# A change to a kernel

A Trainium2 kernel in raw Bass. Each change is traced through the code before it is run; then its result is given, and at the end why.

## The kernel

This version passes the check below. Parts that the changes do not touch are left out, as marked.

~~~python
from contextlib import ExitStack
import concourse.bass as bass
from concourse import mybir
P = 128
ALU = mybir.AluOpType
ACT = mybir.ActivationFunctionType
AX_X = mybir.AxisListType.X
F32 = mybir.dt.float32
F32R = mybir.dt.float32r
F16 = mybir.dt.float16
BF16 = mybir.dt.bfloat16
I32 = mybir.dt.int32
def build_xattn_moe(nc, x, ctx_in, wq, bq, wk, bk, wv, bv, wg, bg, w1, b1, w2, b2, out):
    NB, S, D = x.shape
    NE, _, F = w1.shape
    HEADS = 16
    HD = D // HEADS
    DC = D // P
    FC = F // P
    HC = HEADS // DC
    GH = 4
    NG = HEADS // GH
    VW = 32
    U = 4
    NU = NB // U
    N = NB * S
    TPE = N // P
# ... lines 28 to 33 stand in the diff
    assert S == P and NU >= 2 and NE == 8
    assert HD in (4, 16, 64)
    x_v = x.rearrange("b s d -> s b d")
    out_rows = out.rearrange("b s d -> (b s) d")
    w1_v = w1.rearrange("e (c p) f -> e p c f", p=P)
    w2_v = w2.rearrange("e (c p) d -> e p c d", p=P)
    table = nc.dram_tensor("token_table", [N, ROW], F32).ap()
    table_v = table.rearrange("(b s) d -> b s d", s=S)
    with ExitStack() as stack:
        def sb(name, shape, dt=F32):
            return stack.enter_context(nc.sbuf_tensor(name, shape, dt))
        def sem(name):
            return stack.enter_context(nc.semaphore(name))
        ident = sb("ident", [P, P])
        head_mask = sb("head_mask", [P, HC])
# ... lines 49 to 52 left out
        earlier = sb("earlier", [P, P], BF16)
# ... lines 54 to 57 left out
        iota_i = sb("iota_i", [P, P], I32)
        codes_i = sb("codes_i", [P, U, NE], I32)
        tok_i = sb("tok_i", [P, NB], I32)
# ... lines 61 to 69 left out
        QB = (NE + 1) * FC
# ... lines 71 to 81 left out
        xnT = sb("xnT", [P, DC, P])
# ... lines 83 to 120 left out
        rank_i = sb("rank_i", [P, TOPK, U], I32)
        tile_i = sb("tile_i", [P, TOPK, U], I32)
        slot_i = sb("slot_i", [P, TOPK, U], I32)
        slot_f = sb("slot_f", [P, TOPK, U])
        col_f = sb("col_f", [P, TOPK, U])
        hot_s = sb("hot_s", [P, TOPK * U, P], F16)
        hot_c = sb("hot_c", [P, TOPK * U, P], F16)
        ids = sb("ids", [P, NE * TPE])
        ids_f = sb("ids_f", [P, NE * TPE])
        ids_get = sb("ids_get", [P, NE * TPE], I32)
        ids_put = sb("ids_put", [P, NE * TPE], I32)
        early_get = sb("early_get", [P, 2, 2], I32)
        cw_early = sb("cw_early", [P, 2, NE])
        row_limit = sb("row_limit", [P, 2])
        cnt_i = sb("cnt_i", [P, 2, NE + 1], I32)
        items = sb("items", [P, NE + 1], I32)
# ... lines 137 to 142 stand in the diff
        w1_raw = [sb(f"w1_raw{i}", [P, DC, F]) for i in range(2)]
        w2_raw = [sb(f"w2_raw{i}", [P, FC, D]) for i in range(2)]
        w1_hi = [sb(f"w1_hi{i}", [P, DC, F], F32R) for i in range(2)]
        w2_hi = [sb(f"w2_hi{i}", [P, FC, D], F32R) for i in range(2)]
        w1_lo = [sb(f"w1_lo{i}", [P, DC, F], F32R) for i in range(2)]
        w2_lo = [sb(f"w2_lo{i}", [P, FC, D], F32R) for i in range(2)]
        get_idx = sb("get_idx", [P, 2], I32)
        put_idx = sb("put_idx", [P, 2], I32)
        rows0 = sb("rows0", [P, ROW])
        rows1 = sb("rows1", [P, ROW])
        rows = [rows0, rows1]
        cw_next = sb("cw_next", [P, 2, NE])
        cw_now = sb("cw_now", [P, 2, NE])
        xT_hi = sb("xT_hi", [P, DC, ITEM], F32R)
        xT_lo = sb("xT_lo", [P, DC, ITEM], F32R)
        act_table = sb("act_table", [P, 1])
        act_out = sb("act_out", [P, 1])
        bias_now = [sb(f"bias_now{i}", [P, FC]) for i in range(2)]
        h_chunk = sb("h_chunk", [P, 4, ITEM])
        hT_hi = sb("hT_hi", [P, FC, ITEM], F32R)
        hT_lo = sb("hT_lo", [P, FC, ITEM], F32R)
        b2w = sb("b2w", [P, 2, D])
        yw0 = sb("yw0", [P, D])
        yw1 = sb("yw1", [P, D])
        yw = [yw0, yw1]
        ps = stack.enter_context(nc.psum_tensor("ps", [P, 8, 512], F32))
        PT, OB = 4, 6
        B_NM, B_O, B_X2, B_R = 0, 1, 2, 3
        B_XT, B_VK, B_PV, B_Q = 4, 5, 6, 7
        LG = D
        RK = LG + U * NE
        IDS = 512 - NE * TPE
# ... lines 175 to 180 stand in the diff
        ctx_s = [sem(f"ctx{i}_loaded") for i in range(U)]
        wq_in = sem("query_weights_loaded")
        wk_in = sem("key_weights_loaded")
        wv_in = sem("value_router_weights_loaded")
        small_in = sem("bias_rows_loaded")
        bcast_in = sem("broadcast_biases_loaded")
        b2_in = sem("b2_loaded")
        consts = sem("constants_built")
        pool_step = sem("pool_step")
        bias_ps = sem("biases_transposed")
        dve_step = sem("dve_step")
        stats_done = sem("ln1_stats_done")
        rstd_done = sem("ln1_rstd_done")
        keys_ready = sem("key_mask_and_bias_built")
        rows_ready = sem("row_picks_built")
# ... lines 196 to 241 left out
        cnt_ps = sem("counts_in_psum")
        gets_listed = sem("rows_to_gather_listed")
        lists = sem("lists_ready")
        w1_in = [sem("ffn_w1_0_loaded"), sem("ffn_w1_1_loaded")]
        w2_in = [sem("ffn_w2_0_loaded"), sem("ffn_w2_1_loaded")]
        first_h_ps = sem("first_item_hidden_in_psum")
        first_h_act = sem("first_item_gelu_done")
        idx_s = sem("gather_indices_copied")
        gat = sem("rows_gathered")
        xt_ps = sem("item_transposed")
        xt_sb = sem("item_in_sbuf")
        h_ps = sem("hidden_in_psum")
        h_act = sem("hidden_gelu_done")
        hi_s = sem("weights_high_quarters_done")
        lo1_done = sem("w1_low_part_done")
# ... lines 257 to 262 stand in the diff
        y_ps = sem("y_in_psum")
        b2w_s = sem("weighted_bias_done")
        y1_s = sem("second_half_of_y_scaled")
        y_s = sem("y_scaled")
        cw_moved = sem("cw_moved")
        put_s = [sem("first_half_rows_added"), sem("second_half_rows_added")]
        put_q = sem("put_indices_copied")
        block = stack.enter_context(nc.Block())
        wait_registers = {}
        def wait_alone(eng, signal, value):
            if not isinstance(value, int):
                if eng.engine not in wait_registers:
                    wait_registers[eng.engine] = eng.alloc_register(f"wait_value_{len(wait_registers)}")
                eng.reg_mov(wait_registers[eng.engine], value)
                value = wait_registers[eng.engine]
            eng.wait_ge(consts, 1)
            eng.wait_ge(signal, value)
        def groups(eng, body):
            body(0, False)
            with eng.Fori(1, NU - 1) as q:
# ... lines 283 to 285 left out
        def _(sp):
# ... lines 287 to 296 left out
            for par in (1, 0):
                sp.dma_start(w1_raw[par][:], w1_v[par]).then_inc(w1_in[par], 16)
# ... lines 299 to 318 left out
                    if u == 3 and not last and not (isinstance(q, int) and q == 0):
                        store_cw(q - 1)
            groups(sp, body)
            store_cw(NU - 1)
            def load_w1(e, par):
                sp.dma_start(w1_raw[par][:], w1_v[bass.ds(e, 1)].rearrange("o p c f -> (o p) c f")
                             ).then_inc(w1_in[par], 16)
            def load_w2(e, par):
                sp.dma_start(w2_raw[par][:], w2_v[bass.ds(e, 1)].rearrange("o p c d -> (o p) c d")
                             ).then_inc(w2_in[par], 16)
            sp.wait_ge(first_h_ps, FC)
            load_w1(2, 0)
            sp.wait_ge(y_ps, 1)
            load_w2(2, 0)
            sp.wait_ge(x1_out, NB * 16)
# ... lines 334 to 352 stand in the diff
                sp.reg_add(done, done, n)
            total = sp.snap(done)
            for half in range(2):
                wait_alone(sp, put_s[half], (total + 1) * 16)
        @block.tensor
        def _(pe):
            def rank_group(q):
                pe.wait_ge(pick_s, q + 1)
                rk = ps[:, B_R, RK:RK + U * NE]
                pk = picked[:].rearrange("p u e -> p (u e)")
                pe.matmul(rk, earlier[:], pk, start=True, stop=False)
                for d in range(1, U):
                    pe.matmul(rk[:, d * NE:], ones_bf[:], pk[:, :(U - d) * NE], start=False, stop=False)
                for u in range(U):
                    m = pe.matmul(rk[:, u * NE:(u + 1) * NE], ones_bf[:], run[:], start=False, stop=(u == U - 1))
# ... lines 368 to 401 left out
            def project_q(b):
                pe.wait_ge(tx_sb, b + 1)
                for j in range(DC):
                    for c in range(DC):
                        m = pe.matmul(ps[:, B_Q, j * P:(j + 1) * P], wq_sb[:, c, j * P:(j + 1) * P],
                                      xnT[:, c, :], start=(c == 0), stop=(c == DC - 1))
# ... lines 408 to 535 left out
            g = pe.alloc_register("pe_item")
            pe.reg_mov(g, 2)
            chunks = pe.alloc_register("pe_chunks")
            pe.reg_mov(chunks, 0)
            pairs = pe.alloc_register("pe_pairs")
            pe.reg_mov(pairs, 0)
            def turn_item(k):
                pe.wait_ge(gat, k * 32)
                pe.wait_ge(xt_sb, k)
                for half in range(2):
                    for c in range(DC):
                        m = pe.transpose(ps[:, OB, c * ITEM + half * P:c * ITEM + (half + 1) * P],
                                         rows[half][:, c * P:(c + 1) * P], ident[:])
                m.then_inc(xt_ps, 1)
            second_half = pe.alloc_register("pe_second_half")
            def first_product(par, k, hc):
                pe.wait_ge(xt_hi, k)
                for f in range(FC):
                    if f >= 4:
                        pe.wait_ge(h_act, hc + f - 3)
                    hidden = ps[:, HB[f % 4], 0:ITEM]
                    w_hi, w_lo = (w[par][:, :, f * P:(f + 1) * P] for w in (w1_hi, w1_lo))
                    for c in range(DC):
                        pe.matmul(hidden, w_hi[:, c, :], xT_hi[:, c, :], start=(c == 0), stop=False)
                        pe.matmul(hidden, w_lo[:, c, :], xT_hi[:, c, :], start=False, stop=False)
                    if f == 0:
                        pe.wait_ge(xt_sb, k + 1)
# ... lines 563 to 568 stand in the diff
                    if f % 2 == 0:
                        pe.wait_ge(h_sb, hp + f // 2 + 3)
                    h_hi_f, h_lo_f = (h[:, f, half * P:(half + 1) * P] for h in (hT_hi, hT_lo))
                    m = pe.matmul(y, h_lo_f, w2_hi[par][:, f, :], start=(f == 0), stop=False)
                    if f == 0 and half == 0:
                        m.then_inc(y1_ps, 1)
                    pe.matmul(y, h_hi_f, w2_lo[par][:, f, :], start=False, stop=False)
                    m = pe.matmul(y, h_hi_f, w2_hi[par][:, f, :], start=False, stop=(f == FC - 1))
                return m
            def first_item():
                pe.wait_ge(xt_hi, 1)
                pe.wait_ge(w1_in[0], 16)
                pe.wait_ge(w2_in[0], 16)
                for f in range(FC):
                    if f == 5:
# ... lines 584 to 586 left out
                    for c in range(DC):
                        m = pe.matmul(ps[:, HB[f % 4], 0:ITEM], w1_raw[0][:, c, f * P:(f + 1) * P], x_raw[:, c, :],
                                      start=(c == 0), stop=(c == DC - 1))
                    m.then_inc(first_h_ps, 1)
                turn_item(2)
                counts()
                for f in range(FC):
                    if f == 3:
                        place_ids(NU)
                    pe.wait_ge(first_h_act, f + 1)
                    for half, signal in ((1, y1_ps), (0, y_ps)):
                        m = pe.matmul(ps[:, PT + half, 0:D], h_raw[:, f, half * P:(half + 1) * P], w2_raw[0][:, f, :],
                                      start=(f == 0), stop=(f == FC - 1))
                        if f == FC - 1:
                            m.then_inc(signal, 1)
# ... lines 602 to 616 stand in the diff
                pe.reg_add(pairs, pairs, FC // 2)
            pe.wait_ge(lg_read, NB - 1)
            pe.wait_ge(o_sb, NB)
            pe.wait_ge(o_read, NB)
            turn_item(1)
            turn_x2(NB - 1)
            pe.wait_ge(xn2T_sb, NB)
            logits(NB - 1, U - 1)
            first_item()
            pe.wait_ge(lo1_done, 1)
            item(1, 1, may_be_half=False)
            pe.wait_ge(lists, 1)
# ... lines 629 to 640 stand in the diff
            act.dma_start(bias_rows[NE * FC:QB, :], b1[0].rearrange("(f p) -> f p", p=P)).then_inc(small_in, 16)
            act.dma_start(bias_rows[QB:QB + DC, :], bq.rearrange("(c p) -> c p", p=P)).then_inc(small_in, 16)
            act.dma_start(bias_rows[QB + DC:NBR, :], bk.rearrange("(c p) -> c p", p=P)).then_inc(small_in, 16)
            act.wait_ge(table_s, 1)
            act.activation(act_out[:], act_table[:], ACT.Exp)
            act.dma_start(wv_sb[:], wv.rearrange("(c p) n -> p c n", p=P)).then_inc(wv_in, 16)
            act.dma_start(wg_sb[:], wg.rearrange("(c p) n -> p c n", p=P)).then_inc(wv_in, 16)
            def copy_xT(b):
                act.wait_ge(tx_ps, b + 1)
                if not (isinstance(b, int) and b == 0):
                    act.wait_ge(q_ps, b)
                act.copy(xnT[:], ps[:, B_XT, 0:D].rearrange("p (c n) -> p c n", c=DC)).then_inc(tx_sb, 1)
            def normalise(b, par):
                early = isinstance(b, int) and b < 2 * U
                act.wait_ge(rstd_done, [i for i, end in enumerate(ln1_ends) if end > b][0] if early else NU + 1)
# ... lines 656 to 660 left out
            def copy_v(b, par):
                if not (isinstance(b, int) and b < 2):
                    act.wait_ge(pv_s, b - 1)
                act.copy(v_ext[par][:, :, 0:HD], ps[:, B_VK, 0:D].rearrange("p (h n) -> p h n", h=HEADS)
# ... lines 665 to 671 left out
            def copy_maxT(b):
                act.wait_ge(nmT_ps, b + 1)
                act.copy(negmaxT[:], ps[:, B_NM, 0:P]).then_inc(nmT_sb, 1)
            def copy_x2T(b):
# ... lines 676 to 678 left out
                act.copy(xn2T[:], ps[:, B_X2, 0:D].rearrange("p (c n) -> p c n", c=DC)).then_inc(xn2T_sb, 1)
            def round_quarters(par, quarters, loads=16):
                for j in quarters:
                    if j % 2 == 0:
                        act.wait_ge((w1_in if j < 2 else w2_in)[par], loads)
                    hi, raw = (w1_hi, w1_raw) if j < 2 else (w2_hi, w2_raw)
                    part = slice(0, DC // 2) if j == 0 else slice(DC // 2, DC) if j == 1 else \
                        slice(0, FC // 2) if j == 2 else slice(FC // 2, FC)
                    act.copy(hi[par][:, part, :], raw[par][:, part, :]).then_inc(hi_s, 1)
# ... lines 688 to 695 left out
            def body(q, last):
                for u in range(U):
# ... lines 698 to 717 left out
                    act.copy(oT_sb[:], ps[:, B_PV, :].rearrange("p (g n) -> p g n", g=NG)).then_inc(o_sb, 1)
# ... lines 719 to 743 left out
            act.copy(x_raw, ps[:, OB, :].rearrange("p (c n) -> p c n", c=DC)).then_inc(xt_hi, 1)
# ... lines 745 to 749 left out
            for f in range(FC):
                act.wait_ge(first_h_ps, f + 1)
                act.activation(h_raw[:, f, :], ps[:, HB[f % 4], 0:ITEM], ACT.Gelu_apprx_tanh,
                               bias=bias_now[0][:, f:f + 1]).then_inc(first_h_act, 1)
            act.wait_ge(xt_ps, 2)
            act.copy(xT_hi[:], ps[:, OB, :].rearrange("p (c n) -> p c n", c=DC)).then_inc(xt_hi, 1)
            act.wait_ge(cw_moved, 1)
            for half in range(2):
                m = act.activation(b2w[:, half, :], b2_bc[:, 0, :], ACT.Copy, scale=cw_early[:, half, 0:1])
            m.then_inc(b2w_s, 1)
            g = act.alloc_register("act_chunks")
            act.reg_mov(g, 0)
            def gelu_item(e, par, loads=None):
                k = act.snap(item_no)
                c = act.snap(g)
                for f in range(FC):
                    act.wait_ge(h_ps, c + f + 1)
                    if f % 2 == 0:
                        act.wait_ge(h_sb, act.snap(p) + f // 2 + 1)
# ... lines 769 to 775 stand in the diff
                wait_alone(act, y_s, k + 1)
                for half in range(2):
                    m = act.activation(b2w[:, half, :], b2_bc[:, bass.ds(e, 1), :].rearrange("p o d -> p (o d)"),
                                       ACT.Copy, scale=cw_now[:, half, bass.ds(e, 1)])
                m.then_inc(b2w_s, 1)
                if loads is not None:
                    round_quarters(1 - par, range(2, 4), loads)
                act.reg_add(item_no, item_no, 1)
                act.reg_add(g, g, FC)
                act.reg_add(p, p, FC // 2)
            def expert(e, pair, par):
                n = act.value_load(more_items[0:1, bass.ds(e, 1)], min_val=1, max_val=N // ITEM - 1)
                act.wait_ge(bias_s, e + 1)
                gelu_item(e, par, (pair + par + 1) * 16)
                with act.Fori(0, n) as _i:
                    gelu_item(e, par)
            p = act.alloc_register("act_pairs")
            act.reg_mov(p, 0)
            item_no = act.alloc_register("act_item")
            act.reg_mov(item_no, 2)
# ... lines 796 to 798 left out
            n = act.value_load(left_items[0:1, 1:2], min_val=1, max_val=N // ITEM - 1)
            with act.Fori(0, n) as _i:
                gelu_item(1, 1)
            with act.Fori(1, NE // 2) as pair:
                for par in range(2):
                    expert(pair * 2 + par, pair, par)
            n = act.value_load(left_items[0:1, NE:NE + 1], min_val=1, max_val=N // ITEM - 1)
            act.wait_ge(bias_s, NE + 1)
            with act.Fori(0, n) as _i:
                gelu_item(0, 0)
        @block.vector
        def _(dve):
# ... lines 811 to 815 left out
            def did(m):
                step[0] += 1
                m.then_inc(dve_step, 1)
# ... lines 819 to 823 left out
            def ln1_stats(part):
# ... lines 825 to 831 left out
                dve.tensor_scalar(vare[:, first:end, :], mv[:, first:end, 1:2], 1e-5, None, ALU.add
                                  ).then_inc(stats_done, 1)
            def copy_q(b, par):
                dve.wait_ge(q_ps, b + 1)
                dve.tensor_tensor(qT[par][:], ps[:, B_Q, 0:D].rearrange("p (c n) -> p c n", c=DC),
                                  bias_cols[:, QB:QB + DC].unsqueeze(2).to_broadcast([P, DC, P]),
                                  ALU.add).then_inc(q_sb, 1)
# ... lines 839 to 890 left out
            def low_quarter(e, par, j):
                dve.wait_ge(hi_s, e * 4 + j + 1)
                lo, hi, raw, signal = (w1_lo, w1_hi, w1_raw, lo1_done) if j < 2 else (w2_lo, w2_hi, w2_raw, lo2_done)
                part = slice(0, DC // 2) if j == 0 else slice(DC // 2, DC) if j == 1 else \
                    slice(0, FC // 2) if j == 2 else slice(FC // 2, FC)
                m = dve.tensor_tensor(lo[par][:, part, :], raw[par][:, part, :], hi[par][:, part, :].bitcast(F32),
                                      ALU.subtract)
                if j % 2 == 1:
                    m.then_inc(signal, 1)
            def residual(b, u, initial, meanwhile):
# ... lines 901 to 904 left out
                dve.tensor_tensor(att[:].rearrange("p (h n) -> p h n", h=HEADS), o_v[:, :, 0:HD],
                                  inv_sum[:].unsqueeze(2).to_broadcast([P, HEADS, HD]), ALU.mult).then_inc(o_read, 1)
# ... lines 907 to 909 left out
                dve.tensor_tensor(x1[:], att[:], x_all[:, bass.ds(b, 1), :].rearrange("p o d -> p (o d)"),
                                  ALU.add).then_inc(x1_s, 1)
# ... lines 912 to 916 left out
                dve.tensor_scalar(vare2[:], mv2[:, 1:2], 1e-5, None, ALU.add).then_inc(var2_s, 1)
# ... lines 918 to 922 left out
                dve.tensor_scalar(xn2[:], x1[:], mv2[:, 0:1], rstd2[:], ALU.subtract, ALU.mult).then_inc(xn2_s, 1)
            def read_logits(b, u):
                dve.wait_ge(lg_ps, b + 1)
                dve.tensor_tensor(lg[:, u, :], ps[:, B_R, LG + u * NE:LG + (u + 1) * NE], bg_bc[:], ALU.add
# ... lines 927 to 952 left out
            def route_shift(q):
                dve.wait_ge(lg_read, (q + 1) * U)
                largest(0, lg)
                dve.tensor_tensor(lgs[:], lg[:], bc(biggest[:, 0, :]), ALU.subtract).then_inc(lg_s, 1)
                did(dve.tensor_tensor(eq[:], lg[:], bc(biggest[:, 0, :]), ALU.is_equal))
            def route_mask():
                did(dve.scalar_tensor_tensor(lgm[:], onehot[:, 0], -1e30, lg[:], ALU.mult, ALU.add))
# ... lines 960 to 962 left out
            def route_pick(q):
                dve.wait_ge(rank_ps, q + 1)
                did(dve.tensor_copy(run[:], picks[:]))
                did(dve.tensor_tensor(picked[:], onehot[:, 0], onehot[:, 1], ALU.add))
                settle()
                did(dve.tensor_tensor(pick_sums[:, 0], picked[:, 0], picked[:, 1], ALU.add))
                dve.tensor_tensor(pick_sums[:, 1], picked[:, 2], picked[:, 3], ALU.add).then_inc(pick_s, 1)
                dve.wait_ge(pick_s, q + 1)
            def route_terms(q):
                dve.wait_ge(ex_s, q + 1)
                did(dve.tensor_reduce(ex_sum[:], ex[:], AX_X, ALU.add))
                for k in range(TOPK):
                    did(dve.tensor_tensor(oht[:, k], onehot[:, k], ex[:], ALU.mult))
                settle()
            def route_sums(signal=None):
                did(dve.tensor_reduce(top[:], oht[:], AX_X, ALU.add))
                did(dve.tensor_tensor(pick_sums[:, 0], pick_sums[:, 0], pick_sums[:, 1], ALU.add))
                settle()
                m = dve.tensor_tensor(picks[:], run[:], pick_sums[:, 0], ALU.add)
# ... lines 982 to 985 left out
                did(dve.tensor_tensor(den[:], top[:, 0, :], top[:, 1, :], ALU.add))
                settle()
            def fill_first_items():
                dve.wait_ge(tot_ps, 1)
                dve.wait_ge(totals_s, 1)
                for half in range(2):
                    did(dve.scalar_tensor_tensor(picks[:, 0:2], ps[:, B_R, TOT:TOT + 2], row_limit[:, half:half + 1],
                                                 picks[:, 0:2], ALU.is_lt, ALU.add))
                    settle()
            def list_first_items():
                dve.wait_ge(ids_s, NU)
                dve.tensor_scalar(early_get[:], ids[:].rearrange("p (e t) -> p e t", e=NE)[:, 0:2, 0:2], -1.0, 0.0,
                                  ALU.add, ALU.max).then_inc(early_s, 1)
            def route_inverse():
                did(dve.scalar_tensor_tensor(den[:], ex_sum[:], 1e-8, den[:], ALU.mult, ALU.add))
# ... lines 1001 to 1003 left out
            def route_ranks(q):
                dve.wait_ge(rank_ps, q + 2)
                rk = ps[:, B_R, RK:RK + U * NE].rearrange("p (u e) -> p u e", u=U)
                for k in range(TOPK):
                    m = dve.tensor_tensor(ohr[:, k], onehot[:, k], rk, ALU.mult)
                m.then_inc(rank_read, 1)
                dve.wait_ge(rank_read, q + 1)
            def route_weights(q):
                did(dve.tensor_tensor(wtop[:], top[:], inv_den[:].unsqueeze(1).to_broadcast([P, TOPK, U]), ALU.mult))
                settle()
                did(dve.tensor_tensor(flat(ohw[:]), flat(onehot[:]), experts(wtop[:]), ALU.mult))
                settle()
                dve.wait_ge(cw_out, (q + 1) * 16)
                dve.tensor_tensor(cw[:], ohw[:, 0], ohw[:, 1], ALU.add).then_inc(cw_s, 1)
            def route_places():
                did(dve.tensor_reduce(rank[:], ohr[:], AX_X, ALU.add))
# ... lines 1020 to 1026 left out
            def route_columns():
                did(dve.tensor_copy(slot_f[:], slot_i[:]))
                did(dve.scalar_tensor_tensor(col_f[:], code[:], -float(TPE), tile_i[:], ALU.mult, ALU.add))
# ... lines 1030 to 1033 left out
            def first_of_equals(k):
                settle()
                did(dve.tensor_tensor(eq[:], eq[:], codes[:], ALU.mult))
# ... lines 1037 to 1041 left out
            def one_hots(q, k):
                for u in range(U):
                    dve.tensor_scalar(hot_s[:, k * U + u, :], iota_s[:], slot_f[:, k, u:u + 1], None, ALU.is_equal)
                    m = dve.tensor_scalar(hot_c[:, k * U + u, :], iota_c[:], col_f[:, k, u:u + 1],
                                          tok1[:, bass.ds(q * U + u, 1)], ALU.is_equal, ALU.mult)
                if k == TOPK - 1:
                    m.then_inc(hot_done, 1)
            def route_add(q):
# ... lines 1050 to 1052 left out
                dve.tensor_tensor(ids[:], ids[:], ps[:, B_R, IDS:512], ALU.add).then_inc(ids_s, 1)
# ... lines 1054 to 1061 left out
            dve.memset(cw[:], 0.0).then_inc(cw_out, 16)
            dve.memset(cw_next[:], 0.0).then_inc(xt_sb, 2)
            did(dve.memset(cw_now[:], 0.0))
            dve.memset(yw[1][:], 0.0).then_inc(y1_s, 2)
            dve.memset(yw[0][:], 0.0).then_inc(y_s, 2)
            dve.memset(h_chunk[:, 0, 0:1], 0.0).then_inc(h_sb, 2)
            settle()
            for par in range(2):
                dve.memset(v_ext[par][:, :, HD:HD + 1], 1.0).then_inc(v_set, 1)
            dve.wait_ge(x_in[0], 16)
            ln1_stats(0)
            dve.wait_ge(consts, 1)
            did(dve.tensor_reduce(pair_mask[:], head_mask[:].rearrange("p (i r) -> p r i", r=2), AX_X, ALU.max))
            did(dve.tensor_reduce(is_row[:], ident[:].rearrange("p (i r) -> p r i", i=NG)[:, 0:GH, :], AX_X, ALU.max))
            for half in range(2):
# ... lines 1077 to 1088 stand in the diff
            dve.tensor_copy(pick_row[:], is_row[:].unsqueeze(2).to_broadcast([P, GH, P])).then_inc(rows_ready, 1)
            dve.wait_ge(x_in[1], 16)
            ln1_stats(1)
            copy_q(0, 0)
            row_max(0)
            copy_q(1, 1)
            dve.wait_ge(x_in[2], 16)
            ln1_stats(2)
            dve.wait_ge(bcast_in, 32)
            first_steps = step[0]
            counts = []
            def counted(q, last):
                body(q, last)
                counts.append(step[0])
            groups(dve, counted)
# ... lines 1104 to 1108 left out
            def split_item(k):
                dve.wait_ge(xt_hi, k)
                dve.tensor_tensor(xT_lo[:], ps[:, OB, :].rearrange("p (c n) -> p c n", c=DC),
                                  xT_hi[:].bitcast(F32), ALU.subtract).then_inc(xt_sb, 1)
# ... lines 1113 to 1122 left out
            did(dve.tensor_reduce(rank[:], ohr[:], AX_X, ALU.add))
            did(dve.scalar_tensor_tensor(den[:], ex_sum[:], 1e-8, den[:], ALU.mult, ALU.add))
            settle()
            did(dve.tensor_copy(rank_i[:], rank[:]))
            did(dve.reciprocal(inv_den[:], den[:]))
            settle()
            did(dve.tensor_scalar(tile_i[:], rank_i[:], 7, None, ALU.arith_shift_right))
            did(dve.tensor_scalar(slot_i[:], rank_i[:], P - 1, None, ALU.bitwise_and))
            route_weights(last)
            route_columns()
            dve.wait_ge(cnt_ps, 1)
            for i, size in enumerate((P, ITEM)):
                did(dve.tensor_scalar(cnt_i[:, i], ps[:, B_R, CNT:CNT + NE + 1], float(size - 1), 0.0, ALU.add, ALU.max))
            for k in range(TOPK):
                one_hots(last, k)
            settle()
            did(dve.tensor_scalar(tiles_of[:], cnt_i[:, 0], P.bit_length() - 1, None, ALU.arith_shift_right))
            did(dve.tensor_scalar(cnt_i[:, 1], cnt_i[:, 1], ITEM.bit_length() - 1, None, ALU.arith_shift_right))
            settle()
# ... lines 1142 to 1152 stand in the diff
            dve.wait_ge(ids_s, NU + 1)
            dve.tensor_scalar(ids_get[:], ids[:], -1.0, 0.0, ALU.add, ALU.max).then_inc(gets_listed, 1)
            did(dve.tensor_scalar(ids_f[:], ids[:], 0.0, float(SKIP), ALU.is_equal, ALU.mult))
            dve.wait_ge(gets_listed, 1)
            settle()
            dve.scalar_tensor_tensor(ids_put[:], ids[:], -1.0, ids_f[:], ALU.add, ALU.add).then_inc(lists, 1)
            def scale_half(half, k, weight):
                dve.wait_ge((y_ps, y1_ps)[half], k)
                dve.wait_ge(put_s[half], k * 16)
                dve.scalar_tensor_tensor(yw[half][:], ps[:, PT + half, 0:D], weight, b2w[:, half, :],
                                         ALU.mult, ALU.add).then_inc((y_s, y1_s)[half], 1)
            dve.wait_ge(b2w_s, 1)
            for half in (1, 0):
                scale_half(half, 1, cw_early[:, half, 0:1])
            g = dve.alloc_register("dve_item")
            dve.reg_mov(g, 2)
            pairs = dve.alloc_register("dve_pairs")
            dve.reg_mov(pairs, 0)
            def item(e, next_par=None):
                k = dve.snap(g)
                hp = dve.snap(pairs)
                dve.wait_ge(xt_sb, k + 1)
                dve.wait_ge(y_s, k + 1)
                dve.tensor_copy(cw_now[:], cw_next[:]).then_inc(cw_moved, 1)
                for j in range(FC // 2):
                    two = slice(j * 2, j * 2 + 2)
                    raw = h_chunk[:, j % 2 * 2:j % 2 * 2 + 2, :]
                    dve.wait_ge(h_act, (hp + j) * 2 + 2)
                    dve.tensor_copy(hT_hi[:, two, :], raw).then_inc(h_hi, 1)
                    dve.wait_ge(h_hi, hp + j + 1)
                    dve.tensor_tensor(hT_lo[:, two, :], raw, hT_hi[:, two, :].bitcast(F32), ALU.subtract
                                      ).then_inc(h_sb, 1)
                dve.wait_ge(cw_moved, k)
                take_weights(k + 1)
                split_item(k + 1)
                if next_par is not None:
                    for j in range(2):
                        low_quarter(e, next_par, j)
                dve.wait_ge(b2w_s, k)
                scale_half(1, k, cw_now[:, 1, bass.ds(e, 1)])
                if next_par is not None:
                    low_quarter(e, next_par, 2)
                scale_half(0, k, cw_now[:, 0, bass.ds(e, 1)])
                if next_par is not None:
                    low_quarter(e, next_par, 3)
                dve.reg_add(g, g, 1)
                dve.reg_add(pairs, pairs, FC // 2)
            def take_bias(e, par):
                dve.tensor_copy(bias_now[par][:], bias_cols[:, bass.ds(e * FC, FC)]).then_inc(bias_s, 1)
            def expert(e, par):
                n = dve.value_load(more_items[0:1, bass.ds(e, 1)], min_val=1, max_val=N // ITEM - 1)
                take_bias(e + 1, 1 - par)
                item(e, 1 - par)
                with dve.Fori(0, n) as _i:
                    item(e)
            dve.wait_ge(lists, 1)
            take_bias(2, 0)
            item(1, 0)
            n = dve.value_load(left_items[0:1, 1:2], min_val=1, max_val=N // ITEM - 1)
            with dve.Fori(0, n) as _i:
                item(1)
            with dve.Fori(1, NE // 2) as pair:
                for par in range(2):
                    expert(pair * 2 + par, par)
            n = dve.value_load(left_items[0:1, NE:NE + 1], min_val=1, max_val=N // ITEM - 1)
            with dve.Fori(0, n) as _i:
                item(0)
        @block.gpsimd
        def _(pool):
            n = [0]
            def did(m):
                n[0] += 1
                m.then_inc(pool_step, 1)
# ... lines 1226 to 1245 left out
            did(pool.tensor_scalar(iota_c[:], iota_s[:], -float(NE * TPE), None, ALU.add))
# ... lines 1247 to 1250 left out
            def ln1_rstd(part):
# ... lines 1252 to 1256 left out
                did(pool.tensor_tensor(shift[:, first:end, :], mv[:, first:end, 0:1], rstd[:, first:end, :],
                                       ALU.mult))
                settle()
                pool.tensor_scalar(shift[:, first:end, :], shift[:, first:end, :], -1.0, None, ALU.mult
                                   ).then_inc(rstd_done, 1)
            def add_value_bias(b, par):
                pool.wait_ge(v_sb, b + 1)
                v = v_ext[par][:, :, 0:HD]
                pool.tensor_tensor(v, v, bv_bc[:].rearrange("p (h n) -> p h n", h=HEADS), ALU.add).then_inc(vb_s, 1)
# ... lines 1266 to 1284 left out
            def add_rows(half):
                pool.indirect_dma_start(out_rows, bass.IndirectOffsetOnAxis(put_idx[:, half:half + 1], 0),
                                        yw[half][:], None, bounds_check=N - 1, oob_is_err=False,
                                        compute_op=ALU.add).then_inc(put_s[half], 16)
# ... lines 1289 to 1296 left out
            pool.wait_ge(y_s, 2)
# ... lines 1298 to 1305 left out
            pool.wait_ge(xt_hi, 1)
# ... lines 1307 to 1311 left out
            g = pool.alloc_register("pool_item")
            pool.reg_mov(g, 3)
            col_of_put = pool.alloc_register("pool_column_of_put")
            col_of_next = pool.alloc_register("pool_column_of_next_put")
            pool.reg_mov(col_of_put, 0)
            pool.reg_mov(col_of_next, TPE)
            def put_rows(k):
                for half in range(2):
                    wait_alone(pool, put_s[half], (k - 2) * 16)
                pool.tensor_copy(put_idx[:], ids_put[:, bass.ds(pool.snap(col_of_put), 2)]).then_inc(put_q, 1)
                wait_alone(pool, put_q, k - 2)
                wait_alone(pool, y1_s, k)
                add_rows(1)
                wait_alone(pool, y_s, k)
                add_rows(0)
                pool.reg_mov(col_of_put, col_of_next)
            def next_rows(k, col):
                wait_alone(pool, xt_sb, k)
# ... lines 1330 to 1353 stand in the diff
            put_rows(k)
            put_rows(k + 1)
            wait_alone(pool, gat, k * 32)
_INS = ["x", "ctx_1024", "L0_xattn_wq", "L0_xattn_bq", "L0_xattn_wk", "L0_xattn_bk", "L0_xattn_wv", "L0_xattn_bv",
        "L0_ffn_Wg", "L0_ffn_bg", "L0_ffn_W1", "L0_ffn_b1", "L0_ffn_W2", "L0_ffn_b2"]
def kernel(**inputs):
    import numpy as _np
    import concourse.bacc as _bacc
    from concourse import mybir as _mybir
    from concourse.bass_utils import run_bass_kernel_spmd as _run
    nc = _bacc.Bacc("TRN2", target_bir_lowering=False, num_devices=1)
    arrays, args = {}, []
    for name in _INS:
        a = _np.asarray(inputs[name])
        if name[-2:] in ("wq", "bq", "wk", "bk"):
# ... lines 1369 to 1379 left out
~~~

## The check

Each version is built for the chip and then run in the instruction-level simulator with its race detector on. The run must end, and the outputs must be finite and agree with the reference within bounds. A version can fail by a data race, a semaphore race, a deadlock, NaN or inf, wrong values, a read of memory that it has not written, or a refusal by the build. The simulator fills memory that was never written with NaN and refuses most reads of bytes that still belong to an earlier tile.

## Change 1, to the kernel above

~~~diff
--- before.py
+++ after.py
@@ -28,6 +28,7 @@
     ITEM = 2 * P
     ROW = D + NE
     SKIP = 2 * N
+    PLAN = 64
     SCALE = 1.0 / HD ** 0.5
     TOPK = 2
     ln1_ends = [0, 1] + list(range(U, NB + 1, U))
@@ -137,6 +138,7 @@
         more_items = sb("more_items", [P, NE + 1], I32)
         tiles_of = sb("tiles_of", [P, NE + 1], I32)
         last_full = sb("last_full", [P, NE + 1], I32)
+        plan_base = sb("plan_base", [P, NE + 1], I32)
         taken = sb("taken", [P, NE + 1], I32)
         left_items = sb("left_items", [P, NE + 1], I32)
         pe_plan = sb("pe_plan", [P, NE + 1], I32)
@@ -175,6 +177,7 @@
         TOT = RK + U * NE
         CNT = TOT + NE
         HB = [B_NM, B_O, B_X2, B_Q]
+        x_half = xnT
         x_raw = oT_sb[:].rearrange("p g n -> p (g n)").rearrange("p (c n) -> p c n", c=DC)
         h_raw = pT[:].rearrange("p g j n -> p (g j n)").rearrange("p (f n) -> p f n", f=FC)
         x_in = [sem("x_of_batch_0_loaded"), sem("x_of_group_0_loaded"), sem("other_x_loaded")]
@@ -257,6 +260,7 @@
         lo2_done = sem("w2_low_part_done")
         bias_s = sem("expert_bias_copied")
         xt_hi = sem("item_high_part_done")
+        half_s = sem("item_first_half_copied")
         h_hi = sem("hidden_high_parts_done")
         h_sb = sem("hidden_pairs_split")
         y1_ps = sem("second_half_of_y_in_psum")
@@ -334,19 +338,21 @@
             sp.wait_ge(xn2_out, NB * 16)
             sp.wait_ge(cw_out, (NU + 1) * 16)
             sp.wait_ge(gat, 96)
-            with sp.Fori(0, NE // 2 - 2) as pair:
-                for i in range(2):
-                    sp.wait_ge(lo1_done, pair * 2 + (i + 1))
-                    load_w1(pair * 2 + (i + 3), 1 - i)
-                    sp.wait_ge(lo2_done, pair * 2 + (i + 1))
-                    load_w2(pair * 2 + (i + 3), 1 - i)
-            for i in range(2):
-                sp.wait_ge(lo1_done, NE - 3 + i)
-                load_w1((NE - 1 + i) % NE, 1 - i)
-                sp.wait_ge(lo2_done, NE - 3 + i)
-                load_w2((NE - 1 + i) % NE, 1 - i)
+            sp.wait_ge(lo2_done, 1)
+            load_w2(3, 1)
             sp.wait_ge(lists, 1)
             done = sp.alloc_register("sp_items_done")
+            sp.reg_mov(done, 3)
+            for phase in range(1, NE - 1):
+                wait_alone(sp, y1_ps, sp.snap(done))
+                load_w1((phase + 2) % NE, phase % 2)
+                if phase < NE - 2:
+                    sp.wait_ge(lo2_done, phase + 1)
+                    load_w2((phase + 3) % NE, (phase + 1) % 2)
+                n = sp.value_load(left_items[0:1, phase:phase + 1], min_val=1, max_val=N // ITEM)
+                sp.reg_add(done, done, n)
+                if phase == 1:
+                    sp.reg_add(done, done, 1)
             sp.reg_mov(done, 0)
             for e in range(NE):
                 n = sp.value_load(items[0:1, e:e + 1], min_val=2, max_val=N // ITEM)
@@ -563,6 +569,15 @@
                     for c in range(DC):
                         m = pe.matmul(hidden, w_hi[:, c, :], xT_lo[:, c, :], start=False, stop=(c == DC - 1))
                     m.then_inc(h_ps, 1)
+            def first_product_of_half(par, k, hc):
+                pe.wait_ge(half_s, k - 2)
+                for f in range(FC):
+                    if f >= 4:
+                        pe.wait_ge(h_act, hc + f - 3)
+                    for c in range(DC):
+                        m = pe.matmul(ps[:, HB[f % 4], 0:P], w1_raw[par][:, c, f * P:(f + 1) * P], x_half[:, c, :],
+                                      start=(c == 0), stop=(c == DC - 1))
+                    m.then_inc(h_ps, 1)
             def second_product(par, half, hp):
                 y = ps[:, PT + half, 0:D]
                 for f in range(FC):
@@ -602,15 +617,23 @@
             def item(phase, par, may_be_half=True):
                 k = pe.snap(g)
                 hp = pe.snap(pairs)
-                first_product(par, k, pe.snap(chunks))
-                turn_item(k + 1)
-                pe.wait_ge(lo2_done, phase)
-                pe.wait_ge(y_s, k + 1)
+                hc = pe.snap(chunks)
+                def ahead_of_second():
+                    turn_item(k + 1)
+                    pe.wait_ge(lo2_done, phase)
+                    pe.wait_ge(y_s, k + 1)
+                def whole():
+                    first_product(par, k, hc)
+                    ahead_of_second()
+                    second_product(par, 1, hp)
                 if may_be_half:
                     with pe.If_ne(second_half, 0):
-                        second_product(par, 1, hp)
+                        whole()
+                    with pe.Else():
+                        first_product_of_half(par, k, hc)
+                        ahead_of_second()
                 else:
-                    second_product(par, 1, hp)
+                    whole()
                 second_product(par, 0, hp).then_inc(y_ps, 1)
                 pe.reg_add(g, g, 1)
                 pe.reg_add(chunks, chunks, FC)
@@ -629,12 +652,13 @@
             with pe.Fori(0, NE // 2) as pair:
                 for i in range(2):
                     phase = bass.ds(pair * 2 + (i + 1), 1)
-                    plan = pe.value_load(pe_plan[0:1, phase], min_val=0, max_val=N // ITEM * 2)
+                    plan = pe.value_load(pe_plan[0:1, phase], min_val=0, max_val=N // ITEM * PLAN)
                     wait_alone(pe, lo1_done, pair * 2 + (i + 1))
-                    pe.reg_mov(second_half, plan)
-                    with pe.Fori(0, plan // 2 + 1) as _i:
+                    others = pe.snap(plan // PLAN)
+                    pe.reg_mov(second_half, plan - others * PLAN)
+                    with pe.Fori(0, others + 1) as _i:
                         item(pair * 2 + (i + 1), 1 - i)
-                        pe.reg_add(second_half, second_half, -2)
+                        pe.reg_add(second_half, second_half, -1)
         @block.scalar
         def _(act):
             act.dma_start(bias_rows[0:NE * FC, :], b1.rearrange("e (f p) -> (e f) p", p=P)).then_inc(small_in, 16)
@@ -769,7 +793,9 @@
                     act.activation(h_chunk[:, f % 4, :], ps[:, HB[f % 4], 0:ITEM], ACT.Gelu_apprx_tanh,
                                    bias=bias_now[par][:, f:f + 1]).then_inc(h_act, 1)
                 act.wait_ge(xt_ps, k + 1)
-                act.copy(xT_hi[:], ps[:, OB, :].rearrange("p (c n) -> p c n", c=DC)).then_inc(xt_hi, 1)
+                item_v = ps[:, OB, :].rearrange("p (c n) -> p c n", c=DC)
+                act.copy(xT_hi[:], item_v).then_inc(xt_hi, 1)
+                act.copy(x_half[:], item_v[:, :, 0:P]).then_inc(half_s, 1)
                 if loads is not None:
                     round_quarters(1 - par, range(2), loads)
                 act.wait_ge(cw_moved, k)
@@ -1077,12 +1103,14 @@
                 did(dve.tensor_scalar(row_limit[:, half:half + 1], tok1[:, 0:1], -1.0, float(ITEM + 1 - half * P),
                                       ALU.mult, ALU.add))
             did(dve.memset(taken[:], 0))
+            did(dve.memset(plan_base[:], 1))
             dve.wait_ge(bias_ps, 1)
             did(dve.tensor_copy(bias_cols[:], ps[:, B_R, 0:NBR]))
             settle()
             for e in range(2):
                 dve.tensor_copy(bias_now[e][:], bias_cols[:, e * FC:(e + 1) * FC]).then_inc(bias_s, 1)
                 did(dve.memset(taken[:, (NE, 1)[e]:(NE, 1)[e] + 1], 1))
+                did(dve.memset(plan_base[:, (NE, 1)[e]:(NE, 1)[e] + 1], -PLAN))
             dve.tensor_tensor(key_bias[:],
                               bias_cols[:, QB + DC:NBR].unsqueeze(2).to_broadcast([P, DC, 2]),
                               pair_mask[:].unsqueeze(1).to_broadcast([P, DC, 2]), ALU.mult).then_inc(keys_ready, 1)
@@ -1142,11 +1170,11 @@
             did(dve.tensor_scalar(items[:], cnt_i[:, 1], 2.0, None, ALU.max))
             did(dve.tensor_scalar(more_items[:], cnt_i[:, 1], 2.0, -1.0, ALU.max, ALU.add))
             settle()
+            did(dve.scalar_tensor_tensor(pe_plan[:], more_items[:], float(PLAN), plan_base[:], ALU.mult, ALU.add))
             did(dve.scalar_tensor_tensor(last_full[:], items[:], 2.0, tiles_of[:], ALU.mult, ALU.is_equal))
             did(dve.tensor_tensor(left_items[:], items[:], taken[:], ALU.subtract))
-            did(dve.tensor_tensor(pe_plan[:], more_items[:], taken[:], ALU.subtract))
             settle()
-            did(dve.scalar_tensor_tensor(pe_plan[:], pe_plan[:], 2.0, last_full[:], ALU.mult, ALU.add))
+            did(dve.scalar_tensor_tensor(pe_plan[:], last_full[:], float(PLAN // 2), pe_plan[:], ALU.mult, ALU.add))
             take_weights(2)
             split_item(2)
             route_add(NU)
@@ -1330,24 +1358,29 @@
                 pool.tensor_copy(get_idx[:], ids_get[:, bass.ds(col, 2)]).then_inc(idx_s, 1)
                 wait_alone(pool, idx_s, k - 2)
                 get_rows(get_idx)
-            def item(e, i):
+            def item(column):
                 k = pool.snap(g)
-                col = e * TPE + i * 2
+                col = pool.snap(column)
                 next_rows(k, col)
                 put_rows(k)
                 pool.reg_mov(col_of_next, col)
                 pool.reg_add(g, g, 1)
-            m = pool.value_load(left_items[0:1, 1:2], min_val=1, max_val=N // ITEM - 1)
-            with pool.Fori(0, m) as i:
-                item(1, i + 1)
+            col_of_item = pool.alloc_register("pool_column_of_item")
+            col_of_rest = pool.alloc_register("pool_column_of_rest")
+            def other_items(e, m):
+                pool.reg_mov(col_of_item, e * TPE + m * 2)
+                pool.reg_mov(col_of_rest, e * TPE + 2)
+                with pool.Fori(0, m):
+                    item(col_of_item)
+                    pool.reg_mov(col_of_item, col_of_rest)
+                    pool.reg_add(col_of_rest, col_of_rest, 2)
+            other_items(1, pool.value_load(left_items[0:1, 1:2], min_val=1, max_val=N // ITEM - 1))
             with pool.Fori(2, NE) as e:
                 m = pool.value_load(more_items[0:1, bass.ds(e, 1)], min_val=1, max_val=N // ITEM - 1)
-                item(e, 0)
-                with pool.Fori(0, m) as i:
-                    item(e, i + 1)
-            m = pool.value_load(left_items[0:1, NE:NE + 1], min_val=1, max_val=N // ITEM - 1)
-            with pool.Fori(0, m) as i:
-                item(0, i + 1)
+                pool.reg_mov(col_of_item, e * TPE)
+                item(col_of_item)
+                other_items(e, m)
+            other_items(0, pool.value_load(left_items[0:1, NE:NE + 1], min_val=1, max_val=N // ITEM - 1))
             k = pool.snap(g)
             wait_alone(pool, xt_sb, k)
             get_rows(get_idx)
~~~

### Trace

1. The hunks, in order.
- `PLAN = 64`, a radix for the packed plan word. `plan_base` is a new SBUF tile of 36 bytes per partition. `x_half = xnT` is an alias, F32 `[P, DC, P]`. `half_s` is a new semaphore.
- SP: the w1 loads wait on `y1_ps` instead of `lo1_done`; the w2 loads keep `lo2_done`.
- PE: `first_product_of_half` reads `w1_raw` and `x_half` and writes `HB[..][0:P]`. `item` branches on `second_half`. The plan is decoded by 64.
- ACT: a second copy from bank 6 (OB) into `x_half`, incrementing `half_s`.
- DVE: `plan_base` memsets and new `pe_plan` arithmetic.
- Pool: the last item of an expert is gathered earlier than before.

2. Plan arithmetic. `more_items = max(c,2)-1` and `items = max(c,2)`. For experts 2..7 the word is `more*64 + 1 + 32*full`, so `others = more` and the loop makes `more+1 = items` trips. For columns 1 and 8 the base is -64, so the word is `(more-1)*64 + 32*full` and there are `more = items-1` trips, one item being already taken. With `more >= 1` the word is never below 0, and the maximum `(n-1)*64+33` is under `n*64`.

3. Does the half trip match the gathered item? Pool for expert 2 does `item(col_of_item)` at `e*TPE`, then `other_items` gives columns 2m, 2, 4, .., 2(m-1). On PE `second_half` is 1, or 33 for a full expert, on trip 0 (whole). On trip 1 it is 0 if `last_full` is 0 (half), or 32 if `last_full` is 1 (whole). Later it is -1, -2, or 31 and down, all whole. A full expert reaches 0 wrongly only on trip 33, which needs 34 items. N is not printed as a number, but that size would need over 8000 tokens. For columns 1 and 8 Pool gives 2m first, and `second_half` starts at 0 or 32 on that trip. With m = 1 the only trip is the last item. The pairing holds.

4. Hazards in the plan tiles. The memset of `plan_base` to 1 is followed by `settle()` before the columns are set to -64. `pe_plan` first reads `more_items` after a `settle()`, and another `settle()` precedes the in-place update that reads `last_full`. The PE read is gated by `pe.wait_ge(lists, 1)`, and a `settle()` stands before the `lists` increment. All values are small integers, exact in fp32.

5. Is `w1_raw` still intact when the half product reads it? SP starts with `done = 3`. Item 1 is the first expert-0 item and item 2 the first expert-1 item, so item 3 is trip 0 of phase 1, the only possible half item there. `y1_ps` rises once per item, from item 2 on at the first matmul of half 0, which PE issues after the item's first product; the Trainium skill states that matmuls complete in program order. `load_w1(3, 1)` therefore follows the last raw read of expert 1. Then `done` becomes 4 + left[1], the second item of phase 2, exactly its possible half trip. Phase 3 gets 4 + left[1] + left[2]. Phase 6 loads expert 0 into buffer 0, and phase 8 uses `1 - i = 0`, buffer 0. Phase 7 uses buffer 1, loaded with expert 7 at phase 5. The removed `lo1_done` wait is implied: PE waits `lo1_done` of that phase before the items counted by `y1_ps`.

6. Do the delayed loads deadlock? ACT in the first item of phase 2 wants expert 3's w1, sent at `y1_ps >= 3`, an earlier item. In the first item of phase 3 it wants expert 4's, sent at the second item of phase 2, which exists since `items >= 2`. SP then waits `lo2_done >= 3`, raised by DVE in phase 2's first item from expert 3's w2, sent before the loop by `load_w2(3, 1)`. At phase 5 the wait is `lo2_done >= 6` and it sends expert 0's w2; six loads of each kind are sent in the changed part, as before. No cycle.

7. `half_s` counts. The ACT call for item 2 produces item 3's copy, `half_s = 1`; PE at k = 3 waits `k - 2 = 1`. Each item adds one on both sides. The next write of `x_half` waits `xt_ps >= k+1`, raised by `turn_item(k+1)` after the half product on PE, so it cannot overwrite a live operand. The earlier `xnT` readers in `project_q` are on PE before that same signal.

8. Can PE overwrite bank 6 while ACT still copies `x_half`? In the half branch `half_s` is waited. In the whole branch `first_product` at f = 4 waits `h_act` at `hc + 1`, from a gelu that ACT issues after that copy. The skill says ACT is strict FIFO, and that gelu's increment comes after the copy. `turn_item(k+1)` also waits `xt_sb >= k+1`, so DVE's split has read bank 6.

9. Can ACT's second copy meet DVE on bank 6? `xt_hi` is raised by the first copy; `split_item` then reads `ps[:, OB, :]` while ACT reads `item_v[:, :, 0:P]`. No printed line orders these two reads. The PSUM page of the skill says that two engines on one bank and quadrant collide, reads against reads included. On silicon this is a real fault. Both accesses are reads, so no byte depends on the order. Whether the simulator's detector counts a read against a read is not shown. The place stays open.

10. Values in a half item. The fp32 product of raw weights and raw x needs no low parts. Gelu reads columns 128:256 of the HB banks, left finite by item 2, which is always whole (`may_be_half=False`). PT+1 holds stale finite data; `scale_half(1, ..)` scales it, and its rows carry the SKIP index above `N - 1` with `oob_is_err=False`. Counters `h_ps`, `h_act` and `h_sb` advance by the same amounts in both branches.

11. Operand legality. The half matmul has an F32 stationary of 128 columns, an F32 moving operand of 128 columns, and a 128-column output inside one bank. The `x_half` copy reads PSUM and writes SBUF on ACT, which is allowed. `Else` directly follows its `If_ne`. Pool's column registers are copied by `snap` before use.

12. Weighing. Counts, load order, plan decoding and buffer lifetimes close. The riskiest new access is the second ACT read of bank 6 beside DVE's read; the overwrite side of it closes by `pe.wait_ge(h_act, hc + f - 3)` and `pe.wait_ge(half_s, k - 2)`, and only the read pair remains. If that is counted as a bank conflict, the version fails by B; with two reads and no changed byte, a pass is the likelier forecast.

Verdict before the run: it passes the check (chance of passing: 64 in 100).

### Result

The version failed with a data race.

~~~text
PsumBankConflict: PSUM bank conflict (core 0): DVE READ(ps) and the earlier Activation READ(ps) both use PSUM bank 6, partitions 0-31, and nothing orders them: the earlier instruction is Activation instruction #262 and engine DVE is only synchronized with Activation instructions through #261.
Prior Instruction I-3013 : ACT TensorCopy out=[dt.float32@xnT_set:[[256, 128], [1, 256]]] in=[dt.float32@ps_set+3072:[[4096, 128], [256, 2], [1, 128]]]  update:S[item_first_half_copied]++1
Current Instruction I-4528 : DVE TensorTensor wait:S[item_high_part_done]>=R[DVE_tmp_4478] out=[dt.float32r@xT_lo_set:[[512, 128], [1, 512]]] in=[dt.float32@ps_set+3072:[[4096, 128], [1, 512]], dt.float32@xT_hi_set:[[512, 128], [1, 512]]] op=AluOpType.subtract  update:S[item_in_sbuf]++1
~~~

## Trying a fix

Step 9 found it: Activation #262 is the `x_half` copy, raising `item_first_half_copied`, while DVE's `item_high_part_done` wait reaches only #261, the `xT_hi` copy. Both read bank 6. The copy that raises `xt_hi` must come last, covering every `split_item`.

~~~diff
--- before.py
+++ after.py
@@ -795,6 +795,6 @@
                 act.wait_ge(xt_ps, k + 1)
                 item_v = ps[:, OB, :].rearrange("p (c n) -> p c n", c=DC)
+                act.copy(x_half[:], item_v[:, :, 0:P]).then_inc(half_s, 1)
                 act.copy(xT_hi[:], item_v).then_inc(xt_hi, 1)
-                act.copy(x_half[:], item_v[:, :, 0:P]).then_inc(half_s, 1)
                 if loads is not None:
                     round_quarters(1 - par, range(2), loads)
~~~

With the order swapped, DVE's wait on `xt_hi` covers both ACT reads. The risk moves to PE's half branch, which waits only `half_s` and may start during the `xT_hi` copy. Its products write the HB banks, and `turn_item` reaches bank 6 after `xt_sb`, which DVE raises after `xt_hi`. All earlier gelus still precede `half_s`. No count changes. A second fault hidden in the half path or the delayed loads is the main remaining doubt. Chance of passing: 85 in 100.

The patched version passed the check.

The run confirms that DVE's `xt_hi` wait now covers both ACT reads; it was not run on a chip. The patch cures the fault, but delays the `xT_hi` copy, and so DVE's split and whole products, behind the `x_half` copy. "must come last" is too strong: a wait in `split_item` on `half_s` at `k - 2` would also order the pair. "waits only `half_s`" omits `pe.wait_ge(h_act, hc + f - 3)` from f = 4.

## Why change 1 failed

The PSUM page of the Trainium skill forbids two engines on one bank × quadrant at once, reads included. In the kernel before the change, the `xT_hi` copy was ACT's last read of bank 6 for the item, so `xt_hi` covered every ACT read.

A chip would be exposed too. The page measured ScalarE reads against VectorE reads on one bank and quadrant: when the streams overlap, `PSUM_COLLISION` is raised and readers mostly get wrong data. An overlap here is possible, since `xt_hi` can release DVE while the second copy is still to run on ACT; it was not run on a chip.

The trace in hindsight. Step 9 found the exact pair and then let it go. It cited reads against reads as a collision, but set this aside with "Both accesses are reads, so no byte depends on the order." That contradicts the PSUM page it had just cited, which says that colliding readers mostly get wrong data.

Step 9 also treated the checker's handling of two reads as open. The check's list of failures includes a data race, and step 12 itself allowed that a counted bank conflict would fail the version. The page's rule covers any two engines on a bank × quadrant, so the forecast should have leaned towards a failure.

Step 12 repeated the error by calling a pass likelier. It listed closures for the overwrite by PE, which is a different hazard and does not order DVE against ACT. The recounts of plan words, load order and `half_s` in steps 2, 5, 6 and 7 hold.

To carry over. When a change adds a second ScalarE read of a PSUM bank after the instruction that signals VectorE to read the same bank, check that the signal is on the last ScalarE access; two reads on one bank and quadrant still conflict.
